# A change to a kernel

A Trainium2 kernel in Tile. Each change is traced through the code before it is run; then its result is given, and at the end why.

## The inputs

From the reference program:

~~~python
kernel_name = 'mk_gps_d1_gnn_r8_cf39e1'
~~~

The reference program's inputs, by name, type and shape:

~~~text
x: float32 [12500, 256]
src: int32 [200000]
dst: int32 [200000]
edge_weight: float32 [200000]
L0_gnn_W: float32 [256, 256]
L0_gnn_b: float32 [256]
L0_mix_Wqkv: float32 [1536, 256]
L0_mix_Wout: float32 [256, 512]
L0_mix_bout: float32 [256]
L0_ffn_gate_w: float32 [256, 8]
L0_ffn_gate_b: float32 [8]
L0_ffn_w1: float32 [8, 256, 1024]
L0_ffn_b1: float32 [8, 1024]
L0_ffn_w2: float32 [8, 1024, 256]
L0_ffn_b2: float32 [8, 256]
~~~

## The kernel

This version passes the check below. Parts that the changes do not touch are left out, as marked.

~~~python
from contextlib import ExitStack
import concourse.bass as bass
import concourse.tile as tile
from concourse import mybir
from concourse.bass import ds
from concourse._compat import with_exitstack
F32 = mybir.dt.float32
F32R = mybir.dt.float32r
BF = mybir.dt.bfloat16
I32 = mybir.dt.int32
AF = mybir.ActivationFunctionType
OP = mybir.AluOpType
AX = mybir.AxisListType
PSUM = bass.MemoryType.PSUM
DRAM = bass.MemoryType.DRAM
Off = bass.IndirectOffsetOnAxis
N, D, NE = 12500, 256, 200000
H, DH = 8, 64
E, F, CAP = 8, 1024, 1954
EPS = 1e-5
B = 115
NB = -(-N // B)
NL = N - (NB - 1) * B
NP = NB * B
R = 128
NT = -(-N // R)
RL = N - (NT - 1) * R
NS = -(-NB // 4) * 4
EB = 125
EC = NE // EB
CT = 16
NCH = EC // CT
RC = 48
CH = (0, 16, 46, NCH)
TB = (0, 2, 6, 16)
LCAP = TB[-1] * 128
# ... lines 37 to 43 stand in the diff
RBR = NOJOB + JR
W = 4
WAVES = (6, 9, 13, 17, 22)
WEND = 10
HOT = 4096.0
BIG = 1.0e6
FMAX = 3.4028234663852886e38
MAGIC = 12582912.0
@with_exitstack
def gps_layer(ctx: ExitStack, tc: tile.TileContext, x, src, dst, ew, gW, gb, Wqkv, Wout, bout,
              gate_w, gate_b, w1, b1, w2, b2, out):
    nc = tc.nc
    V, S, G, T, SY = nc.vector, nc.scalar, nc.gpsimd, nc.tensor, nc.sync
    ctx.enter_context(tc.manual_schedule())
    cst = ctx.enter_context(tc.tile_pool(name="cst", bufs=1))
    dram = ctx.enter_context(tc.tile_pool(name="dram", bufs=1, space=DRAM))
    xn_d = dram.tile([NT * R, D], F32, name="xn_d")
    h_d = dram.tile([NP, D], F32, name="h_d")
    b1_d = dram.tile([E, 128, F // 128], F32, name="b1_d")
    b2_d = dram.tile([E, 2, D], F32, name="b2_d")
    xt_d = dram.tile([NT, 128, 4 * R], F32, name="xt_d")
    L_d = dram.tile([LRR // RC, 2 * RC], F32, name="L_d")
    rb_d = dram.tile([RBR, RW], F32, name="rb_d")
# ... lines 67 to 70 left out
    ident = cst.tile([128, 128], F32, name="ident")
    V.tensor_scalar(ident, dif, 0.0, None, op0=OP.is_equal)
    identb = cst.tile([128, 128], BF, name="identb")
    V.tensor_copy(identb, ident)
    lows = cst.tile([128, 128], BF, name="lows")
    V.tensor_scalar(lows, dif, 0.0, None, op0=OP.is_gt)
    V.scalar_tensor_tensor(lows, identb, HOT, lows, op0=OP.mult, op1=OP.add)
    lowi = cst.tile([128, 128], BF, name="lowi")
    V.tensor_scalar(lowi, dif, 0.0, None, op0=OP.is_ge)
# ... lines 80 to 84 left out
    V.tensor_copy(io4, iof[:, :, None].to_broadcast([128, 128, 4]))
    ut_i = cst.tile([128, CT, CT + 1], I32, name="ut_i")
    G.iota(ut_i, pattern=[[-1, CT], [1, CT + 1]], base=0, channel_multiplier=0)
    U = cst.tile([128, CT, CT + 1], BF, name="U")
    V.tensor_scalar(U, ut_i, 0.0, None, op0=OP.is_gt)
    brow = cst.tile([2, 2, D], F32, name="brow")
    for k, a in enumerate((gb, bout)):
        SY.dma_start(brow[:, k], bcast(a, 2, D))
    V.tensor_add(brow[:, 0], brow[:, 0], brow[:, 1])
    bhl = cst.tile([2, D], F32R, name="bhl")
    bh = cst.tile([2, D], F32R, name="bh")
    V.tensor_copy(bh, brow[:, 0])
    first = cst.tile([2, 1], F32, name="first")
    V.tensor_copy(first, ident[:2, :1])
    V.tensor_tensor(brow[:, 1], brow[:, 0], bh, op=OP.subtract)
    V.tensor_tensor(brow[:, 0], bh, brow[:, 1], op=OP.subtract)
    V.scalar_tensor_tensor(bhl, brow[:, 0], first, brow[:, 1], op0=OP.mult, op1=OP.add)
    ones2 = cst.tile([2, 128], F32R, name="ones2")
    V.tensor_copy(ones2, onesb[:2])
    epsc = cst.tile([128, 1], F32, name="epsc")
    V.memset(epsc, EPS)
    nhot = cst.tile([128, 1], F32, name="nhot")
    V.memset(nhot, -HOT)
# ... lines 108 to 113 stand in the diff
            for c in range(2):
                T.matmul(p, lhs(h, c), rhs(k, c), start=(first and i == 0 and c == 0), stop=(last and i == 2 and c == 1))
    Mw = cst.tile([128, 2, 2, D], F32R, name="Mw")
    ga = ctx.enter_context(tc.tile_pool(name="ga", bufs=2))
    zr = ga.tile([128, 512], F32, name="zr", bufs=1)
    G.memset(zr, 0.0)
    def zero_fill(v):
        v = v.rearrange("a b -> (a b)").rearrange("(p q) -> p q", p=128)
        per = v.shape[1]
        for q in range(0, per, 512):
            n = min(per, q + 512) - q
            SY.dma_start(v[:, q:q + n], zr[:, :n])
            yield
    WgT = cst.tile([128, 2, 2, D], F32R, name="WgT")
    ecst = ctx.enter_context(ExitStack())
    ep = ecst.enter_context(tc.tile_pool(name="ep", bufs=1))
    key = ep.tile([EB, EC], F32, name="key")
    sbh = ep.tile([EB, EC], BF, name="sbh")
    wv = ep.tile([EB, EC], F32, name="wv")
    SY.dma_start(wv, ew.rearrange("(p c) -> p c", p=EB))
    with tc.tile_pool(name="ep0", bufs=1) as ep0:
        si = ep0.tile([EB, EC], I32, name="si")
        di = ep0.tile([EB, EC], I32, name="di")
        SY.dma_start(si, src.rearrange("(p c) -> p c", p=EB))
        SY.dma_start(di, dst.rearrange("(p c) -> p c", p=EB))
# ... lines 139 to 141 left out
        V.tensor_scalar(sb, sf, 1.0 / B, -(B - 1) / (2 * B), op0=OP.mult, op1=OP.add)
        V.tensor_scalar(sb, sb, MAGIC, None, op0=OP.add)
        V.tensor_scalar(sb, sb, MAGIC, None, op0=OP.subtract)
        V.tensor_copy(sbh, sb)
        V.scalar_tensor_tensor(sf, sb, -float(B), sf, op0=OP.mult, op1=OP.add)
        V.tensor_copy(key, di)
        V.scalar_tensor_tensor(key, key, 128.0, sf, op0=OP.mult, op1=OP.add)
# ... lines 149 to 170 left out
    def sort_one(c):
# ... lines 172 to 174 left out
        V.tensor_tensor(d["O"], io4[:EB, None, :NS].to_broadcast([EB, 4, NS, 4]), wide(sbh[:, cs], NS),
                        op=OP.is_equal)
    def sort_hot(c):
        d = C[c]
        d["pf"] = sps.tile([NS, CT + 1], F32, name="pq")
        for t in range(CT):
            T.matmul(d["pf"], d["O"][:, t // 4, :, t % 4], U[:EB, t, :], start=(t == 0), stop=(t == CT - 1))
        d["oi"] = so.tile([NS, 1], I32, name="oi", bufs=6)
        of = so.tile([NS, 1], F32, name="of")
        V.tensor_scalar(of, cnt[:, 0:1], float(LCAP), 2.0, op0=OP.min, op1=OP.mult)
        V.tensor_add(d["oi"], of, lbase)
    def sort_sum(c):
        d = C[c]
        pf = d.pop("pf")
        d["cc"] = so.tile([NS, CT], BF, name="cc")
        S.activation(d["cc"], pf[:, :CT], AF.Copy)
# ... lines 191 to 194 left out
    def sort_count(c, g):
        d = C[c]
        pc = d["pc", g] = sps.tile([EB, 4, NS], F32, name="pc")
        T.matmul(pc, lows[:EB, :EB], d["O"][:, g].rearrange("p s t -> p t s"), start=True, stop=False)
        for t in range(4):
            T.matmul(pc[:, t, :], d["cc"][:, 4 * g + t:4 * g + t + 1].to_broadcast([NS, EB]),
                     identb[:NS, :NS], start=False, stop=(t == 3))
    def sort_mask(c, g):
# ... lines 203 to 205 left out
        S.activation(d["cb"][:, g].rearrange("p s t -> p t s"), d.pop(("pc", g)), AF.Relu, bias=nhot[:EB])
    def sort_fold(c):
        d = C[c]
        cb = d.pop("cb")
        d["f2"] = so.tile([EB, 4, NS // 2, 4], BF, name="f2")
        V.tensor_tensor(d["f2"], cb[:, :, :NS // 2], cb[:, :, NS // 2:], op=OP.add)
    def sort_rank(c):
        d = C[c]
        f2 = d.pop("f2")
# ... lines 215 to 220 left out
    def sort_hit(c):
        d = C[c]
        d["R"] = so.tile([EB, 4, RC, 4], BF, name="R")
        V.tensor_tensor(d["R"], io4[:EB, None, :RC].to_broadcast([EB, 4, RC, 4]), wide(d["rk"], RC), op=OP.is_equal)
        d["Rm"] = so.tile([EB, 4, 4, RC, 2], F32, name="Rm")
    def sort_value(c, k):
        d = C[c]
        cs = slice(c * CT, (c + 1) * CT)
        V.tensor_tensor(d["Rm"][:, :, :, :, k], d["R"].rearrange("p g r t -> p g t r"),
                        (key, wv)[k][:, cs].rearrange("p (g t) -> p g t", t=4)[:, :, :, None].to_broadcast([EB, 4, 4, RC]),
                        op=OP.mult)
    def sort_wide(c, u):
# ... lines 233 to 236 left out
        S.activation(d["Of"][:, us].rearrange("p g t s -> p g s t"), d["O"][:, us], AF.Copy)
    def sort_place(c, u):
# ... lines 239 to 241 left out
        for t in range(4 * u, 4 * u + 4):
            T.matmul(d["pm"], d["Of"][:, u, t % 4, :], d["Rm"][:, u, t % 4], start=(t == 0), stop=(t == CT - 1))
    def sort_take(c):
        d = C[c]
        d["ms"] = so.tile([NS, RC, 2], F32, name="ms", bufs=3)
        S.activation(d["ms"], d.pop("pm"), AF.Copy)
    def sort_store(c):
        d = C.pop(c)
# ... lines 250 to 261 left out
    def sort_gen():
        for i in range(NCH + 3):
            for s, st in enumerate(STEPS):
                for f, back, *a in st:
                    if 0 <= i - back < NCH:
                        f(i - back, *a)
                yield (i - 2 if s >= 2 else i - 3), COST[s]
    sg = sort_gen()
    with tc.tile_pool(name="zp", bufs=2) as zp:
        xg, mv, rs, xn = {}, {}, {}, {}
        def ln_load(g):
            nb = min(4, NT - g)
            xg[g] = zp.tile([R, 4, D], F32, name="xg", bufs=3)
            if g + nb < NT:
                SY.dma_start(xg[g][:, :nb], x[g * R:(g + nb) * R].rearrange("(b p) d -> p b d", p=R))
                return
            V.memset(xg[g][:, nb - 1], 0.0)
            if nb > 1:
                SY.dma_start(xg[g][:, :nb - 1], x[g * R:(NT - 1) * R].rearrange("(b p) d -> p b d", p=R))
            SY.dma_start(xg[g][:RL, nb - 1], x[(NT - 1) * R:])
        def ln_stats(g):
            nb = min(4, NT - g)
            st = zp.tile([R, 4, 6], F32, name="st")
            mv[g] = zp.tile([R, 4, 2], F32, name="mv")
            for b in range(nb):
                V.bn_stats(st[:, b], xg[g][:, b])
            for b in range(nb):
                V.bn_aggr(mv[g][:, b], st[:, b])
            rs[g] = zp.tile([R, 2, 4], F32, name="rs")
            S.activation(rs[g][:, 0, :nb], mv[g][:, :nb, 1], AF.Sqrt, bias=epsc[:R])
        def ln_norm(g):
            nb = min(4, NT - g)
            r = rs.pop(g)
            V.reciprocal(r[:, 0, :nb], r[:, 0, :nb])
            V.scalar_tensor_tensor(r[:, 1, :nb], mv.pop(g)[:, :nb, 0], -1.0, r[:, 0, :nb], op0=OP.mult, op1=OP.mult)
            xn = zp.tile([R, 4, D], F32, name="xn")
            for b in range(nb):
                S.activation(xn[:, b], xg[g][:, b], AF.Identity, bias=r[:, 1, b:b + 1], scale=r[:, 0, b:b + 1])
            xg.pop(g)
            SY.dma_start(xn_d[g * R:(g + nb) * R].rearrange("(b p) d -> p b d", p=R), xn[:, :nb])
        def ln_gen():
            ln_load(0)
            ln_load(4)
            for g in range(0, NT + 4, 4):
                if g < NT:
                    ln_stats(g)
                yield
                if 0 <= g - 4 < NT:
                    ln_norm(g - 4)
                if g + 8 < NT:
                    ln_load(g + 8)
                yield
        zg = ln_gen()
        next(zg)
        for a, v in ((wg, gW.rearrange("(a p) c -> p a c", p=128)), (wo, Wout.rearrange("(a p) c -> p a c", p=128)),
# ... lines 317 to 319 left out
            SY.dma_start(a, v)
        sdone0 = lns = 0
        for k, _ in sg:
# ... lines 323 to 325 left out
            while lns < 58 * sdone0 / (8 * CH[1]):
# ... lines 327 to 330 left out
    at = wcst.enter_context(tc.tile_pool(name="at", bufs=2, side="right"))
    aps = ctx.enter_context(tc.tile_pool(name="aps", bufs=1, space=PSUM))
    ml, gt, sel, acc, old = {}, {}, {}, {}, {}
    LEAD = 10
    now = dict(P=0.0, E=0.0, V=0.0, A=0.0)
    def spend(cost):
        for k, c in zip("EVA", cost):
            if c:
                now[k] = max(now[k], now["P"]) + c
    def fits(cost):
        return all(now[k] <= now["P"] + 1500 for k, c in zip("EVA", cost) if c)
# ... lines 342 to 353 left out
    def lists(k, q):
# ... lines 355 to 359 left out
        SY.dma_start(mt[:, :ng].rearrange("p a b c -> p a (b c)"), lv)
# ... lines 361 to 371 left out
    def fetch(k, i):
# ... lines 373 to 377 left out
        now["P"] = max(now["P"], now["E"] - 8000, now["V"] - 8000) + 1045
    def select(k, i):
# ... lines 380 to 382 left out
        V.tensor_scalar(sel[i], iof[:, :B], ml[k, "sl", q][:, j, t:t + 1], ml[k, "mt", q][:, j, t, 1:2],
                        op0=OP.is_equal, op1=OP.mult)
# ... lines 385 to 388 left out
    def load_old(k, p):
        if k and 2 * p < NB:
            old[p] = ga.tile([B, 2, D], F32, name="old")
            v, n = rows_of(h_d, p)
            SY.dma_start(old[p][:, :n], v)
    def keep(k, p):
        v, n = rows_of(h_d, p)
        e = ga.tile([B, 2, D], F32, name="new")
        a = acc.pop(p)
        if k:
            V.tensor_tensor(e[:, :n], a[:, :n], old.pop(p)[:, :n], op=OP.add)
            spend((0, 600, 0))
        else:
            S.activation(e[:, :n], a[:, :n], AF.Copy)
            spend((0, 0, 550))
        SY.dma_start(v, e[:, :n])
    def gather(k, beside):
# ... lines 406 to 414 left out
        for i in range(nt):
# ... lines 416 to 430 left out
            T.matmul(acc[p][:, t // tb], sel.pop(i), gt.pop(i), start=(t % tb == 0), stop=(t % tb == tb - 1))
# ... lines 432 to 437 left out
    def attn_gen():
        cent = wp.tile([128, 128], F32, name="cent")
        V.tensor_copy(cent, ident)
# ... lines 441 to 443 left out
        for a in range(8):
            p = aps.tile([128, 2, 128], F32, name="kvp")
            for c in range(2):
                T.matmul(p[:, c, :], wkv[:, a, c * 128:(c + 1) * 128], cent, start=True, stop=True)
            split(WkvT[:, 0, :, a * 128:(a + 1) * 128], WkvT[:, 1, :, a * 128:(a + 1) * 128], p)
            yield (440, 400, 400)
        for a in range(2):
            p = aps.tile([128, 2, 128], F32, name="kvp")
            for c in range(2):
                T.transpose(p[:, c, :], wg[:, a, c * 128:(c + 1) * 128], ident)
            split(WgT[:, 0, :, a * 128:(a + 1) * 128], WgT[:, 1, :, a * 128:(a + 1) * 128], p)
            yield (250, 400, 400)
        for a in range(4):
            p = aps.tile([128, 2, 128], F32, name="kvp")
            for c in range(2):
                T.transpose(p[:, c, :], wo[:, c, a * 128:(a + 1) * 128], ident)
            S.activation(WoT[:, a, :], p.rearrange("p a b -> p (a b)"), AF.Copy)
            yield (250, 0, 400)
        pb = aps.tile([128, 2, 128], F32, name="kvp")
        T.transpose(pb[:, 0, :64], b1r, ident[:64, :64])
        b1t = wp.tile([128, E, F // 128], F32, name="b1t")
        S.activation(b1t.rearrange("p a b -> p (a b)"), pb[:, 0, :64], AF.Copy)
        SY.dma_start(b1_d.rearrange("e p f -> p e f"), b1t)
        b2h = wp.tile([E, 2, D], F32R, name="b2h")
        split(b2h[:, 0], b2h[:, 1], b2r)
        SY.dma_start(b2_d, b2h.bitcast(F32))
        yield (150, 300, 500)
        dots = aps.tile([128, 4, 128], F32, name="dots")
        xa, xt, sq, kv, ss = {}, {}, {}, {}, {}
        def load(b):
            xa[b] = at.tile([R, D], F32, name="xa", bufs=4)
            SY.dma_start(xa[b], xn_d[b * R:(b + 1) * R])
        def turn(b):
            p = px[b] = aps.tile([128, 2, R], F32, name="kvp") if "x" not in px else px["x"].tile(
                [128, 2, R], F32, name="py" if b % 2 else "pl")
            a = xa.pop(b)
            for c in range(2):
                T.transpose(p[:, c, :], a[:, c * 128:(c + 1) * 128], ident)
            xt[b] = at.tile([128, 2, 2, R], F32R, name="axt", bufs=3)
            S.activation(xt[b][:, 0], p, AF.Copy)
# ... lines 484 to 490 stand in the diff
            p = (px["x"] if u and "x" in px else aps).tile([R, 512], F32, name="kvp")
            mul3(p, lambda h, c: xt[b][:, h, c, :], lambda h, c: WkvT[:, h, c, u * 512:(u + 1) * 512])
            S.activation(sq[b][:, u * 8:u * 8 + 8, :].rearrange("p a b -> p (a b)"), p, AF.Square)
            S.activation(kv[b][:, u], p, AF.Copy)
        def var(b):
            ss[b] = at.tile([R, 16], F32, name="ss")
            V.tensor_reduce(ss[b], sq.pop(b), axis=AX.X, op=OP.add)
            V.tensor_scalar(ss[b], ss[b], 1.0 / DH, EPS, op0=OP.mult, op1=OP.add)
            V.tensor_tensor(ss[b][:, :8], ss[b][:, :8], ss[b][:, 8:], op=OP.mult)
            S.activation(ss[b][:, :8], ss[b][:, :8], AF.Sqrt)
        def scale(b):
            s = ss.pop(b)
            V.reciprocal(s[:, :8], s[:, :8])
            v = kv[b][:, 1].rearrange("p (a b) -> p a b", a=8)
            V.tensor_tensor(v, v, s[:, :8, None].to_broadcast([R, 8, DH]), op=OP.mult)
        def dot(b, hh):
            for h in hh:
                hs = slice(h * 128, h * 128 + 128)
                T.matmul(dots[:, h, :], kv[b][:, 0, hs], kv[b][:, 1, hs], start=(b == 0 and h == 0),
                         stop=(b == NT - 1 and h == 3), skip_group_check=True)
        def is_tile(b):
            return 0 <= b < NT
        load(0)
        load(1)
        for i in range(NT + 3):
            if i + 2 < NT:
                load(i + 2)
            if is_tile(i):
# ... lines 519 to 525 stand in the diff
            if is_tile(i - 2):
                var(i - 2)
            if is_tile(i - 3):
# ... lines 529 to 535 stand in the diff
            if is_tile(i - 3):
                dot(i - 3, (2, 3))
            yield (440, 650, 0)
        db = at.tile([128, 4, 128], F32, name="sq")
        V.memset(db, 0.0)
        for u in range(2):
            us = slice(u * 64, u * 64 + 64)
            S.activation(db[us, :, us], dots[us, :, us], AF.Copy, scale=1.0 / N)
        Tt = at.tile([128, 4, D], F32, name="kv", bufs=3)
        yield (0, 0, 0)
        for h in range(4):
            p = aps.tile([128, D], F32, name="kvp")
            T.matmul(p, db[:, h, :], Wq[:, h, :], start=True, stop=True)
            S.activation(Tt[:, h, :], p, AF.Copy)
            yield (440, 0, 0)
        for c in range(2):
            p = aps.tile([128, D], F32, name="kvp")
            for h in range(4):
                T.matmul(p, Tt[:, h, c * 128:(c + 1) * 128], WoT[:, h, :], start=(h == 0), stop=(h == 3))
            split(Mw[:, 0, c, :], Mw[:, 1, c, :], p)
            yield (1750, 300, 300)
    ag = Stream(attn_gen())
    zrg = zero_fill(rb_d)
    left = [8 * (CH[k + 1] + 2) + 3 for k in range(3)]
    sdone = [sdone0]
    def beside_sort(k, i, n):
# ... lines 562 to 564 left out
        while sdone[0] < w0 + (w1 - w0) * (i + 1) / n:
            sdone[0] += 1
            spend(next(sg, (0, (0, 0, 0)))[1])
        while not ag.done and fits((1, 1, 1)):
# ... lines 569 to 576 left out
    V.tensor_scalar(ov[:, 0:1], cnt[:, 1:2], float(RC), None, op0=OP.is_gt)
    V.tensor_scalar(ov[:, 1:2], cnt[:, 0:1], float(LCAP), None, op0=OP.is_gt)
    po = sps.tile([2, NS], F32, name="pq")
    T.matmul(po, ov, ident[:NS, :NS], start=True, stop=True)
    o1 = so.tile([2, 1], F32, name="o1")
    V.tensor_reduce(o1, po, axis=AX.X, op=OP.max)
    po2 = sps.tile([1, 2], F32, name="pq")
    T.matmul(po2, o1, ident[:2, :2], start=True, stop=True)
    o2 = so.tile([1, 1], F32, name="o2")
    V.tensor_reduce(o2, po2, axis=AX.X, op=OP.max)
# ... lines 587 to 590 left out
    with tc.If(badv > 0):
        with tc.tile_pool(name="fb", bufs=1) as fb, tc.tile_pool(name="fbp", bufs=1, space=PSUM) as fbp:
# ... lines 593 to 595 left out
            with tc.For_i(0, EC) as i:
# ... lines 597 to 599 left out
                for t, a in ((s_i, src), (d_i, dst), (w_i, ew)):
                    SY.dma_start(t, a.rearrange("(c p) -> c p", p=EB)[ds(i, 1), :].rearrange("c p -> p c"))
                m = fb.tile([EB, D], F32, name="m")
                G.indirect_dma_start(out=m, out_offset=None, in_=xn_d[:, :], in_offset=Off(ap=d_i[:, :1], axis=0))
                V.tensor_scalar(m, m, w_i, None, op0=OP.mult)
# ... lines 605 to 607 left out
                T.matmul(pe, s_f.to_broadcast([EB, EB]), ident[:EB, :EB], start=True, stop=True)
                eq = fb.tile([EB, EB], F32, name="eq")
                V.tensor_scalar(eq, pe, s_f, None, op0=OP.is_equal)
                pq = fbp.tile([EB, D], F32, name="pq")
                T.matmul(pq, eq, m, start=True, stop=True)
                low = fb.tile([EB, EB], F32, name="low")
                V.tensor_scalar(low, dif[:EB, :EB], 0.0, None, op0=OP.is_lt)
                V.tensor_tensor(low, low, eq, op=OP.mult)
                du = fb.tile([EB, 1], F32, name="du")
                V.tensor_reduce(du, low, axis=AX.X, op=OP.add)
                V.tensor_scalar(du, du, BIG, None, op0=OP.mult)
# ... lines 619 to 621 left out
                G.indirect_dma_start(out=cur, out_offset=None, in_=h_d[:, :], in_offset=Off(ap=s_i[:, :1], axis=0))
                V.tensor_add(cur, cur, pq)
                G.indirect_dma_start(out=h_d[:, :], out_offset=Off(ap=w_x[:, :1], axis=0), in_=cur, in_offset=None,
                                     bounds_check=N - 1, oob_is_err=False)
    rp = ctx.enter_context(tc.tile_pool(name="rp", bufs=2))
    cps = ctx.enter_context(tc.tile_pool(name="cps", bufs=1, space=PSUM))
    px["x"] = cps
    gwt = rp.tile([128, 2, E], F32, name="gwt", bufs=1)
    SY.dma_start(gwt, gate_w.rearrange("(a p) e -> p a e", p=128))
    gbt = rp.tile([128, E], F32, name="gbt", bufs=1)
    SY.dma_start(gbt, bcast(gate_b, 128, E))
    rev = rp.tile([128, E], F32, name="rev", bufs=1)
    V.tensor_scalar(rev, iof[:, :E], -1.0, float(E), op0=OP.mult, op1=OP.add)
    lim = rp.tile([128, E], F32, name="lim", bufs=1)
    V.tensor_scalar(lim, iof[:, :E], float(ES), float(CAP), op0=OP.mult, op1=OP.add)
    base = rp.tile([128, E], F32, name="base", bufs=1)
    V.tensor_scalar(base, iof[:, :E], float(ES), -1.0, op0=OP.mult, op1=OP.add)
    tok = rp.tile([128, 1], F32, name="tok", bufs=1)
    G.iota(tok, pattern=[[1, 1]], base=1, channel_multiplier=1, allow_small_or_imprecise_dtypes=True)
    there = rp.tile([128, 1], F32, name="there", bufs=1)
    V.tensor_scalar(there, tok, float(RL), None, op0=OP.is_le)
    RG = 4
# ... lines 644 to 649 stand in the diff
        return a[:, :, None].to_broadcast([R, RG, E])
    def bce(a):
        return a[:R, None, :].to_broadcast([R, RG, E])
    def nr(q):
        return min(RG, NT - q * RG)
    def load_pair(i):
        A["xt", i] = rp.tile([128, 2, 2, 2, R], F32R, name="xt", bufs=3)
        SY.dma_start(A["xt", i].rearrange("p b h a r -> p b (h a r)").bitcast(F32),
                     xt_d[2 * i:2 * i + 2].rearrange("b p f -> p b f"))
        for k, v in (("h", h_d), ("e", x)):
            e = A[k, i] = rp.tile([R, 2, D], F32, name=k, bufs=3)
            if 2 * i + 2 < NT:
                SY.dma_start(e, v[2 * i * R:(2 * i + 2) * R].rearrange("(b p) d -> p b d", p=R))
                continue
            V.memset(e[:, 1], 0.0)
            SY.dma_start(e[:, 0], v[2 * i * R:(2 * i + 1) * R])
            SY.dma_start(e[:RL, 1], v[(2 * i + 1) * R:N])
    def turn_h(i):
        h = A.pop(("h", i))
        p = A["ph", i] = cps.tile([128, 2, 2, R], F32, name="pl")
# ... lines 670 to 678 stand in the diff
        py = A["py", i]
        xt, ht = A["xt", i], A["ht", i]
        mul3(py[:, b], lambda h, c: xt[:, b, h, c, :], lambda h, c: Mw[:, h, c, :], last=False)
        mul3(py[:, b], lambda h, c: ht[:, h, b, c, :], lambda h, c: WgT[:, h, c, :], first=False, last=False)
        T.matmul(py[:, b], ones2[:, :R], bhl, start=False, stop=True)
# ... lines 684 to 721 stand in the diff
    def logit(i):
        pl = A["pl", i] = aps.tile([R, 2, E], F32, name="dots")
        lt = A.pop(("lt", i))
        for b in range(2):
            for c in range(2):
                T.matmul(pl[:, b], lt[:, b, c, :], gwt[:, c, :], start=(c == 0), stop=(c == 1))
    def bias(i):
        q, j = i // 2, i % 2 * 2
        if j == 0:
            A["lg", q] = rp.tile([R, RG, E], F32, name="lg")
            if nr(q) < RG:
                V.memset(A["lg", q], 0.0)
        V.tensor_tensor(A["lg", q][:, j:j + 2], A.pop(("pl", i)), bce(gbt)[:, :2], op=OP.add)
    def soft(q):
        lg = A["lg", q]
        mx = rp.tile([R, RG], F32, name="mx")
        V.tensor_reduce(mx, lg, axis=AX.X, op=OP.max)
        V.tensor_tensor(lg, lg, bc(mx), op=OP.subtract)
# ... lines 740 to 746 stand in the diff
        V.reciprocal(sm, sm)
        V.tensor_tensor(lg, lg, bc(sm), op=OP.mult)
        V.tensor_reduce(pr, lg, axis=AX.X, op=OP.max)
        V.tensor_tensor(t3, lg, bc(pr), op=OP.is_equal)
        V.tensor_tensor(t3, t3, bce(rev), op=OP.mult)
        V.tensor_reduce(sm, t3, axis=AX.X, op=OP.max)
        oh = A["oh", q] = rp.tile([R, RG, E], F32, name="oh", bufs=3)
        V.tensor_tensor(oh, bce(rev), bc(sm), op=OP.is_equal)
        if q == NG - 1:
            n = nr(q)
            V.tensor_scalar(oh[:, n - 1], oh[:, n - 1], there[:R], None, op0=OP.mult)
            if n < RG:
                V.memset(oh[:, n:], 0.0)
        ohb = A["ohb", q] = rp.tile([R, 2 * RG + 1, E], BF, name="ohb")
        V.memset(ohb, 0.0)
        V.tensor_copy(ohb[:, RG:2 * RG], oh)
    def place(q):
        ohb = A.pop(("ohb", q))
        pp = A["pp", q] = aps.tile([R, RG + 1, E], F32, name="dots")
        T.matmul(pp, lowi[:R, :R], ohb[:, RG:], start=True, stop=False)
        for d in range(1, RG + 1):
            T.matmul(pp, onesb[:R, :R], ohb[:, RG - d:2 * RG + 1 - d], start=False, stop=(d == RG))
    def slot(q):
        pp, oh, row = A.pop(("pp", q)), A.pop(("oh", q)), A["row", q]
        t3 = rp.tile([R, RG, E], F32, name="t4")
        s = rp.tile([R, RG], F32, name="rsl")
        e_ = rp.tile([R, RG], F32, name="rsm")
        V.tensor_tensor(t3, pp[:, :RG], bce(base), op=OP.add)
        V.tensor_tensor(base[:R], base[:R], pp[:, RG], op=OP.add)
        V.tensor_tensor(t3, t3, oh, op=OP.mult)
        V.tensor_reduce(s, t3, axis=AX.X, op=OP.add)
        V.tensor_tensor(t3, oh, bce(lim), op=OP.mult)
        V.tensor_reduce(e_, t3, axis=AX.X, op=OP.add)
        V.tensor_tensor(e_, s, e_, op=OP.is_ge)
# ... lines 781 to 787 stand in the diff
        if not (0 <= q < NG and j < nr(q)):
            return
        G.indirect_dma_start(out=rb_d[:, :], out_offset=Off(ap=A["si", q][:, j:j + 1], axis=0),
                             in_=A["row", q][:, j], in_offset=None, bounds_check=NOJOB - 1, oob_is_err=False)
        now["P"] += 1045
# ... lines 793 to 799 stand in the diff
            return kept[0] * B >= min(N, 2 * (i + 1) * R) or kept[0] == NB
        for i in range(2):
            while not ready(i):
                yield None
            load_pair(i)
            yield (0, 0, 0)
        for i in range(npair + 1):
# ... lines 807 to 833 stand in the diff
                yield None
            for k in range(2 * q, min(2 * q + 2, npair)):
                turn(k)
                yield (500, 0, 0)
                turned(k)
                yield (0, 0, 600)
                logit(k)
                yield (120, 0, 0)
                bias(k)
            soft(q)
            yield (0, 400, 100)
            pick(q)
            yield (0, 1000, 0)
            place(q)
            yield (200, 0, 0)
            slot(q)
            yield (0, 1000, 0)
            sends.extend((q, j) for j in range(nr(q)))
    done = rp.tile([1, E], F32, name="done", bufs=1)
    V.memset(done, 0.0)
    incl = rp.tile([1, E, E], F32, name="incl", bufs=1)
    V.tensor_tensor(incl, iof[:1, :E, None].to_broadcast([1, E, E]), iof[:1, None, :E].to_broadcast([1, E, E]),
                    op=OP.is_ge)
    est = rp.tile([1, E], F32, name="est", bufs=1)
    V.tensor_scalar(est, iof[:1, :E], float(ES), -1.0, op0=OP.mult, op1=OP.add)
    def todo(counts, last):
        av, fl = rp.tile([1, E], F32, name="av"), rp.tile([1, E], F32, name="fl")
        V.tensor_tensor(av, counts, est, op=OP.subtract)
        if last:
            V.tensor_scalar(av, av, float(CAP), float(JR - 1), op0=OP.min, op1=OP.add)
        else:
            V.tensor_scalar(fl, av, float(CAP), float(JR - 1), op0=OP.is_ge, op1=OP.mult)
            V.scalar_tensor_tensor(av, av, float(CAP), fl, op0=OP.min, op1=OP.add)
        V.tensor_scalar(av, av, 1.0 / JR, -(JR - 1) / (2.0 * JR), op0=OP.mult, op1=OP.add)
        V.tensor_scalar(av, av, MAGIC, None, op0=OP.add)
        V.scalar_tensor_tensor(av, av, MAGIC, done, op0=OP.subtract, op1=OP.subtract)
        return av
    def choose(counts, n, last):
        def t(name, *sh):
            return rp.tile([1, *sh], F32, name=name)
        av = todo(counts, last)
        pr, cm, ej, tj, dj = t("pr", E), t("cm", W, E), t("ej", W), t("tj", W), t("dj", W)
        x3 = t("x3", E, E)
        w3 = t("w3", W, E)
        V.tensor_tensor(x3, incl, av[:, None, :].to_broadcast([1, E, E]), op=OP.mult)
        V.tensor_reduce(pr, x3, axis=AX.X, op=OP.add)
        jj = iof[:1, :W]
        V.tensor_tensor(cm, pr[:, None, :].to_broadcast([1, W, E]), jj[:, :, None].to_broadcast([1, W, E]), op=OP.is_le)
        V.tensor_reduce(ej, cm, axis=AX.X, op=OP.add)
        V.tensor_tensor(w3, cm, pr[:, None, :].to_broadcast([1, W, E]), op=OP.mult)
        V.tensor_reduce(tj, w3, axis=AX.X, op=OP.max)
        V.tensor_tensor(w3, ej[:, :, None].to_broadcast([1, W, E]), iof[:1, None, :E].to_broadcast([1, W, E]), op=OP.is_equal)
        V.tensor_tensor(w3, w3, done[:, None, :].to_broadcast([1, W, E]), op=OP.mult)
        V.tensor_reduce(dj, w3, axis=AX.X, op=OP.add)
        V.tensor_tensor(dj, dj, tj, op=OP.subtract)
        V.tensor_tensor(dj, dj, jj, op=OP.add)
        job = rp.tile([1, 2, W], I32, name="job", bufs=3)
        V.tensor_scalar(tj, ej, float(ES), None, op0=OP.mult)
        V.scalar_tensor_tensor(tj, dj, float(JR), tj, op0=OP.mult, op1=OP.add)
        V.tensor_scalar(job[:, 0], tj, float(NOJOB), None, op0=OP.min)
        V.tensor_scalar(job[:, 1], ej, float(E - 1), None, op0=OP.min)
        V.tensor_tensor(pr, pr, av, op=OP.subtract)
        V.tensor_scalar(pr, pr, -1.0, float(n), op0=OP.mult, op1=OP.add)
        V.tensor_scalar(pr, pr, 0.0, None, op0=OP.max)
        V.tensor_tensor(pr, pr, av, op=OP.min)
        V.tensor_tensor(done, done, pr, op=OP.add)
        spend((0, 2200, 0))
        return job
    JB = {}
    fx = {}
    def job_load(n, job, k):
        rv = nc.sync.value_load(job[0:1, 0, k:k + 1], min_val=0, max_val=NOJOB)
        ev = nc.sync.value_load(job[0:1, 1, k:k + 1], min_val=0, max_val=E - 1)
        xp = fx["pool"]
        rt = xp.tile([128, 2, RW], F32, name="rt", bufs=3)
        SY.dma_start(rt, rb_d[ds(rv, JR)].rearrange("(a p) c -> p a c", p=128))
        b1t = xp.tile([128, 8], F32, name="b1t", bufs=3)
        SY.dma_start(b1t, b1_d[ds(ev, 1)].rearrange("e p f -> p (e f)"))
        b2t = xp.tile([2, D], F32R, name="b2t", bufs=3)
        SY.dma_start(b2t.bitcast(F32), b2_d[ds(ev, 1)].rearrange("e h d -> (e h) d"))
        JB[n] = dict(rt=rt, ev=ev, b1=b1t, b2=b2t)
    def w_load(n, k, p):
        j = JB[n]
        t = j["ws", k, p] = fx["pool"].tile([128, 2, 256], F32, name="ws", bufs=6)
        if k == 1:
            SY.dma_start(t, w1[ds(j["ev"], 1), :, p * 256:p * 256 + 256].rearrange("e (a p) f -> p (e a) f", p=128))
        else:
            SY.dma_start(t, w2[ds(j["ev"], 1), p * 256:p * 256 + 256].rearrange("e (a p) d -> p (e a) d", p=128))
    def w_part(n, k, p, lo):
        j = JB[n]
        if k == 1:
            if p == 0 and not lo:
                j["w1"] = fx["pool"].tile([128, 2, 2, F], F32R, name="w1h", bufs=1)
            w = j["w1"][:, :, :, p * 256:p * 256 + 256]
        else:
            if p == 0 and not lo:
# ... lines 930 to 947 stand in the diff
    def job_up(n, p):
        j = JB[n]
        if p == 0:
            j["h"] = fx["pool"].tile([128, 2, 8, JR], F32R, name="hT", bufs=1)
        j["ph", p] = ph = (cps if p % 2 else aps).tile([128, 2, JR], F32, name="kvp")
        for u in range(2):
            f = 2 * p + u
            mul3(ph[:, u], lambda h, c: j["w1"][:, h, c, f * 128:(f + 1) * 128],
                 lambda h, c: j["x"][:, h, c].rearrange("p i r -> p (i r)"))
    def h_part(n, p, lo):
        j = JB[n]
        fs = slice(2 * p, 2 * p + 2)
        if not lo:
            hf = j["hf", p] = fx["pool"].tile([128, 2, JR], F32, name="hf", bufs=3)
            for u in range(2):
                S.activation(hf[:, u], j["ph", p][:, u], AF.Relu, bias=j["b1"][:, 2 * p + u:2 * p + u + 1])
        half(lo, j["h"][:, 0, fs], j["h"][:, 1, fs], j["hf", p])
    def job_down(n, p):
        j = JB[n]
        if p == 0:
            j["py"] = cps.tile([128, 2, D], F32, name="jy")
        for i in range(2):
            if p == 0:
                T.matmul(j["py"][:, i], ones2, j["b2"], start=(i == 0), stop=False, skip_group_check=True)
            for f in (2 * p, 2 * p + 1):
                for h, w in HL:
                    T.matmul(j["py"][:, i], j["h"][:, h, f, i * 128:i * 128 + 128], j["w2"][:, w, f, :], start=False,
                             stop=(p == 3 and i == 1 and f == 7 and (h, w) == HL[-1]), skip_group_check=True)
    def y_part(n):
# ... lines 977 to 983 stand in the diff
        y, rt = j["y"][:, i], j["rt"][:, i]
        if i == 0:
# ... lines 986 to 993 stand in the diff
        V.tensor_scalar(v, y, -FMAX, -1.0e4, op0=OP.is_lt, op1=OP.mult)
        V.tensor_tensor(u, u, v, op=OP.add)
# ... lines 996 to 1002 stand in the diff
                             bounds_check=N - 1, oob_is_err=False)
        now["P"] += 1045
        if i:
            del JB[n]
    def jobs(n0, n1, load):
        def is_job(n):
            return n0 <= n < n1
        while not load(n0):
            yield None
        yield (0, 0, 0)
        for t in range(8 * n0 - 12, 8 * n1 + 5):
            n, s = divmod(t, 8)
            if is_job(n):
                if s < 4:
# ... lines 1017 to 1022 stand in the diff
            if r < 4 and is_job(m):
                w_part(m, 2, r, True)
            if r >= 4 and is_job(m + 1):
                w_part(m + 1, 1, r - 4, True)
            if s == 7 and is_job(n + 1):
                x_part(n + 1, True)
            m, r = divmod(t - 2, 8)
            if r < 4 and is_job(m):
                h_part(m, r, True)
            last = n == n1
            if s in (1, 3) and n - 2 in JB:
                for i in range(2) if last else (s == 3,):
                    job_put(n - 2, int(i))
            if last and s in (1, 2) or not last and s in (4, 7) and is_job(n - 1):
                job_out(n - 1, int(s in (2, 7)))
            if last and s in (3, 4):
                job_put(n - 1, s - 3)
            yield (1400, 1300, 0)
            if s < 4 and is_job(n):
                w_part(n, 2, s, False)
            if s >= 4 and is_job(n + 1):
                w_part(n + 1, 1, s - 4, False)
            if s == 6 and is_job(n + 1):
                x_part(n + 1, False)
            m, r = divmod(t - 1, 8)
            if r < 4 and is_job(m):
                h_part(m, r, False)
            if s == 0 and is_job(n - 1):
                y_part(n - 1)
            if s == 7 and is_job(n + 2):
                load(n + 2)
            m, r = divmod(t + 4, 8)
            if r < 4 and is_job(m):
                w_load(m, 2, r)
            if r >= 4 and is_job(m + 1):
                while not load(m + 1):
                    yield None
                w_load(m + 1, 1, r - 4)
            yield (0, 0, 1350)
    NJ = W * len(WAVES) + WEND
    def job_gen():
        wave = None
        got = 0
        def load(n):
            nonlocal got, wave
            if n in JB:
                return True
            if n == got:
                k = n // W
                q = sent[0]
                if q < (WAVES[k] if k < len(WAVES) else NG):
                    return False
                w = min(W, NJ - n)
                wave = choose(snap[q - 1], w, q == NG)
                got += w
            job_load(n, wave, n % W)
            return True
        yield from jobs(0, NJ, load)
    streams = [Stream(f()) for f in (row_gen, route_gen, job_gen)]
    def work(limit):
        n = 0
        while n < limit and fits((1, 1, 1)):
            n += 1
            if not ag.done:
                if ag.step():
                    continue
                if ag.done:
                    wcst.close()
# ... lines 1091 to 1098 stand in the diff
            return
    def beside_second(i, n):
        kept[0] = max(0, (i - 1) // (2 * (TB[3] - TB[2])) * 2)
        work(4)
    gather(2, beside_second)
    kept[0] = NB
    while sends or not all(g.done for g in streams):
        now["P"] += 1045
        work(4)
    av = todo(base[:1], True)
    nl = rp.tile([1, 1], F32, name="nl")
    V.tensor_reduce(nl, av, axis=AX.X, op=OP.add)
    V.tensor_scalar(nl, nl, 1.0 / W, (W - 1) / (2.0 * W), op0=OP.mult, op1=OP.add)
    V.tensor_scalar(nl, nl, MAGIC, None, op0=OP.add)
    nw = rp.tile([1, 1], I32, name="nw")
    V.tensor_scalar(nw, nl, MAGIC, None, op0=OP.subtract)
    nv = nc.values_load(nw[0:1, 0:1], min_val=0, max_val=E * (CAP // JR + 1) // W)
    with tc.For_i(0, nv):
        wave = choose(base[:1], W, True)
        def load(n):
            if n not in JB:
                job_load(n, wave, n)
            return True
# ... lines 1122 to 1140 left out
~~~

## The check

Each version is built for the chip and then run in the instruction-level simulator with its race detector on. The run must end, and the outputs must be finite and agree with the reference within bounds. A version can fail by a data race, a semaphore race, a deadlock, NaN or inf, wrong values, a read of memory that it has not written, or a refusal by the build. The simulator fills memory that was never written with NaN and refuses most reads of bytes that still belong to an earlier tile. Tile gives a tile its slot at its first write; tiles of one tag take their slots in the order in which the code first writes them, while other ready work may be reordered; a deadlock over slots is found when the kernel is built.

## Change 1, to the kernel above

~~~diff
--- before.py
+++ after.py
@@ -37,7 +37,7 @@
 LROW = LCAP + RC
 LRR = -(-NS * LROW // (64 * RC)) * 64 * RC
 GB = 12
-RW = 2 * D + 2
+RW = D + 4
 ES = 2048
 JR = 256
 NOJOB = E * ES
@@ -108,6 +108,11 @@
     def split(hi, lo, v):
         S.activation(hi, v, AF.Copy)
         V.tensor_tensor(lo, v, hi, op=OP.subtract)
+    def half(lo, h, l, v):
+        if lo:
+            V.tensor_tensor(l, v, h, op=OP.subtract)
+        else:
+            S.activation(h, v, AF.Copy)
     HL = ((0, 0), (0, 1), (1, 0))
     def mul3(p, lhs, rhs, first=True, last=True):
         for i, (h, k) in enumerate(HL):
@@ -484,7 +489,7 @@
         def low(b):
             V.tensor_tensor(xt[b][:, 1], px.pop(b), xt[b][:, 0], op=OP.subtract)
             SY.dma_start(xt_d[b], xt[b].rearrange("p h a r -> p (h a r)").bitcast(F32))
-        def half(b, u):
+        def project(b, u):
             if u == 0:
                 kv[b] = at.tile([R, 2, 512], F32, name="kv", bufs=3)
                 sq[b] = at.tile([R, 16, DH], F32, name="sq")
@@ -519,7 +524,7 @@
                 turn(i)
                 yield (250, 0, 300)
             if is_tile(i - 1):
-                half(i - 1, 0)
+                project(i - 1, 0)
             if is_tile(i):
                 low(i)
             yield (1330, 340, 1050)
@@ -529,7 +534,7 @@
                 dot(i - 3, (0, 1))
             yield (440, 1300, 100)
             if is_tile(i - 1):
-                half(i - 1, 1)
+                project(i - 1, 1)
             yield (1330, 0, 1050)
             if is_tile(i - 2):
                 scale(i - 2)
@@ -644,6 +649,7 @@
     NG = -(-NT // RG)
     A = {}
     snap = {}
+    when = {}
     sent = [0]
     kept = [0]
     def bc(a):
@@ -670,9 +676,10 @@
         for b in range(2):
             for c in range(2):
                 T.transpose(p[:, b, c, :], h[:, b, c * 128:(c + 1) * 128], ident)
-    def turned_h(i):
-        ht = A["ht", i] = rp.tile([128, 2, 2, 2, R], F32R, name="ht")
-        split(ht[:, 0], ht[:, 1], A.pop(("ph", i)))
+    def turned_h(i, lo):
+        if not lo:
+            A["ht", i] = rp.tile([128, 2, 2, 2, R], F32R, name="ht")
+        half(lo, A["ht", i][:, 0], A["ht", i][:, 1], A["ph", i])
     def mix(i, b):
         if b == 0:
             A["py", i] = cps.tile([R, 2, D], F32, name="py")
@@ -684,38 +691,38 @@
     def stat(i):
         q, j = i // 2, i % 2 * 2
         if j == 0:
-            A["row", q] = rp.tile([R, RG, RW], F32, name="row", bufs=3)
-            A["mv", q] = rp.tile([R, RG, 2], F32, name="rmv", bufs=3)
+            A["row", q] = rp.tile([R, RG, RW], F32, name="row", bufs=4)
         row = A["row", q]
-        V.tensor_tensor(row[:, j:j + 2, D:2 * D], A.pop(("py", i)), A.pop(("e", i)), op=OP.add)
+        V.tensor_tensor(row[:, j:j + 2, :D], A.pop(("py", i)), A.pop(("e", i)), op=OP.add)
         st = rp.tile([R, 2, 6], F32, name="rst")
         for b in range(2):
-            V.bn_stats(st[:, b], row[:, j + b, D:2 * D])
+            V.bn_stats(st[:, b], row[:, j + b, :D])
         for b in range(2):
-            V.bn_aggr(A["mv", q][:, j + b], st[:, b])
+            V.bn_aggr(row[:, j + b, D:D + 2], st[:, b])
         if j + 2 == nr(q):
             n = nr(q)
             A["rs", q] = rp.tile([R, RG], F32, name="rrs")
-            S.activation(A["rs", q][:, :n], A["mv", q][:, :n, 1], AF.Sqrt, bias=epsc[:R])
+            S.activation(A["rs", q][:, :n], row[:, :n, D + 1], AF.Sqrt, bias=epsc[:R])
     def keep_rows(q):
         row, n = A["row", q], nr(q)
         if q == NG - 1:
             n -= 1
-            SY.dma_start(out[(NT - 1) * R:], row[:RL, n, D:2 * D])
-        SY.dma_start(out[q * RG * R:(q * RG + n) * R].rearrange("(b p) d -> p b d", p=R), row[:, :n, D:2 * D])
+            SY.dma_start(out[(NT - 1) * R:], row[:RL, n, :D])
+        SY.dma_start(out[q * RG * R:(q * RG + n) * R].rearrange("(b p) d -> p b d", p=R), row[:, :n, :D])
     def norm(q):
-        rs, mv, row = A.pop(("rs", q)), A.pop(("mv", q)), A["row", q]
+        rs, row = A.pop(("rs", q)), A["row", q]
         n = nr(q)
-        V.reciprocal(rs[:, :n], rs[:, :n])
+        V.reciprocal(row[:, :n, D + 1], rs[:, :n])
+        nrm = A["nrm", q] = rp.tile([R, RG, D], F32, name="nrm")
         for j in range(n):
-            V.tensor_scalar(row[:, j, :D], row[:, j, D:2 * D], mv[:, j, 0:1], rs[:, j:j + 1],
+            V.tensor_scalar(nrm[:, j], row[:, j, :D], row[:, j, D:D + 1], row[:, j, D + 1:D + 2],
                             op0=OP.subtract, op1=OP.mult)
     def turn(i):
         q, j = i // 2, i % 2 * 2
         p = A["pt", i] = aps.tile([128, 2, 2, R], F32, name="dots")
         for b in range(2):
             for c in range(2):
-                T.transpose(p[:, b, c, :], A["row", q][:, j + b, c * 128:(c + 1) * 128], ident)
+                T.transpose(p[:, b, c, :], A["nrm", q][:, j + b, c * 128:(c + 1) * 128], ident)
     def turned(i):
         A["lt", i] = rp.tile([128, 2, 2, R], F32, name="lt")
         S.activation(A["lt", i], A.pop(("pt", i)), AF.Copy)
@@ -740,7 +747,7 @@
         S.activation(lg, lg, AF.Exp)
     def pick(q):
         lg, row = A.pop(("lg", q)), A["row", q]
-        pr = row[:, :, 2 * D]
+        pr = row[:, :, D + 2]
         sm = rp.tile([R, RG], F32, name="sm")
         t3 = rp.tile([R, RG, E], F32, name="t3")
         V.tensor_reduce(sm, lg, axis=AX.X, op=OP.add)
@@ -781,7 +788,7 @@
         si = A["si", q] = rp.tile([R, RG], I32, name="rsi", bufs=3)
         V.scalar_tensor_tensor(si, e_, BIG, s, op0=OP.mult, op1=OP.add)
         for j in range(RG):
-            V.tensor_scalar(row[:, j, 2 * D + 1:2 * D + 2], tok[:R], float((q * RG + j) * R), None, op0=OP.add)
+            V.tensor_scalar(row[:, j, D + 3:D + 4], tok[:R], float((q * RG + j) * R), None, op0=OP.add)
         snap[q] = rp.tile([1, E], F32, name="snap", bufs=3)
         V.tensor_copy(snap[q], base[:1])
     def send(q, j):
@@ -793,7 +800,9 @@
         if j == nr(q) - 1:
             del A["si", q], A["row", q]
             sent[0] = q + 1
+            when[q] = now["P"]
     npair = NT // 2
+    LAG = 12000
     normed = [0]
     def row_gen():
         def ready(i):
@@ -807,27 +816,32 @@
             if i < npair:
                 turn_h(i)
                 yield (500, 0, 0)
-                turned_h(i)
+                turned_h(i, False)
             if i:
                 mix(i - 1, 1)
-                yield (1400, 600, 600)
+                yield (1400, 0, 600)
                 if i + 1 < npair:
                     while not ready(i + 1):
                         yield None
                     load_pair(i + 1)
-                while (i - 1) // 2 > sent[0] + 2:
+                q = (i - 1) // 2 - 4
+                while q >= 0 and not (q in when and when[q] + LAG <= now["P"]):
                     yield None
+            if i < npair:
+                turned_h(i, True)
+            if i:
                 stat(i - 1)
                 yield (0, 2100, 100)
             if i < npair:
                 mix(i, 0)
-                yield (1400, 0, 0)
+                yield (1400, 600, 0)
             if i and (i % 2 == 0 or i == npair):
                 norm((i - 1) // 2)
                 keep_rows((i - 1) // 2)
                 normed[0] += 1
                 yield (0, 1300, 100)
     sends = []
+    due = [0]
     def route_gen():
         for q in range(NG):
             while normed[0] <= q:
@@ -930,18 +944,20 @@
                 j["w2"] = fx["pool"].tile([128, 2, 8, D], F32R, name="w2h", bufs=1)
             w = j["w2"][:, :, 2 * p:2 * p + 2]
         half(lo, w[:, 0], w[:, 1], j["ws", k, p])
-    def half(lo, h, l, v):
-        if lo:
-            V.tensor_tensor(l, v, h, op=OP.subtract)
-        else:
-            S.activation(h, v, AF.Copy)
+    def job_norm(n):
+        j = JB[n]
+        rt = j["rt"]
+        nrm = j["nrm"] = fx["pool"].tile([128, 2, D], F32, name="jn", bufs=1)
+        for i in range(2):
+            V.tensor_scalar(nrm[:, i], rt[:, i, :D], rt[:, i, D:D + 1], rt[:, i, D + 1:D + 2],
+                            op0=OP.subtract, op1=OP.mult)
     def job_turn(n):
         j = JB[n]
         j["x"] = fx["pool"].tile([128, 2, 2, 2, 128], F32R, name="xe")
         p = j["px"] = cps.tile([128, 2, 2, 128], F32, name="kvp")
         for i in range(2):
             for c in range(2):
-                T.transpose(p[:, c, i, :], j["rt"][:, i, c * 128:(c + 1) * 128], ident)
+                T.transpose(p[:, c, i, :], j["nrm"][:, i, c * 128:(c + 1) * 128], ident)
     def x_part(n, lo):
         j = JB[n]
         half(lo, j["x"][:, 0], j["x"][:, 1], j["px"])
@@ -977,7 +993,7 @@
         j = JB[n]
         j["y"] = fx["pool"].tile([128, 2, D], F32, name="y", bufs=1)
         for i in range(2):
-            S.activation(j["y"][:, i], j["py"][:, i], AF.Copy, scale=j["rt"][:, i, 2 * D:2 * D + 1])
+            S.activation(j["y"][:, i], j["py"][:, i], AF.Copy, scale=j["rt"][:, i, D + 2:D + 3])
     def job_out(n, i):
         j = JB[n]
         xp = fx["pool"]
@@ -986,8 +1002,8 @@
             j["u"] = xp.tile([128, 2, D], F32, name="u", bufs=1)
             j["tj"] = xp.tile([128, 2], I32, name="tj")
             ti = xp.tile([128, 2], F32, name="ti")
-            V.tensor_scalar(ti, j["rt"][:, :, 2 * D + 1], 0.0, BIG, op0=OP.is_equal, op1=OP.mult)
-            V.scalar_tensor_tensor(j["tj"], j["rt"][:, :, 2 * D + 1], -1.0, ti, op0=OP.add, op1=OP.add)
+            V.tensor_scalar(ti, j["rt"][:, :, D + 3], 0.0, BIG, op0=OP.is_equal, op1=OP.mult)
+            V.scalar_tensor_tensor(j["tj"], j["rt"][:, :, D + 3], -1.0, ti, op0=OP.add, op1=OP.add)
         u = j["u"][:, i]
         V.tensor_scalar(u, y, FMAX, 1.0e4, op0=OP.is_gt, op1=OP.mult)
         v = xp.tile([128, D], F32, name="v", bufs=1)
@@ -996,7 +1012,7 @@
         fin = xp.tile([128, D], I32, name="v", bufs=1)
         V.tensor_scalar(fin, y, 0.0, 0.0, op0=OP.mult, op1=OP.is_equal)
         V.copy_predicated(u, fin, y)
-        V.tensor_tensor(u, u, rt[:, D:2 * D], op=OP.add)
+        V.tensor_tensor(u, u, rt[:, :D], op=OP.add)
     def job_put(n, i):
         j = JB[n]
         G.indirect_dma_start(out=out, out_offset=Off(ap=j["tj"][:, i:i + 1], axis=0), in_=j["u"][:, i], in_offset=None,
@@ -1017,6 +1033,8 @@
                     job_up(n, s)
                 else:
                     job_down(n, s - 4)
+            if s == 4 and is_job(n + 1):
+                job_norm(n + 1)
             if s == 5 and is_job(n + 1):
                 job_turn(n + 1)
             m, r = divmod(t - 1, 8)
@@ -1091,8 +1109,9 @@
                     fx["stack"] = ctx.enter_context(ExitStack())
                     fx["pool"] = fx["stack"].enter_context(tc.tile_pool(name="xp", bufs=2, side="right"))
                 continue
-            if sends:
+            if sends and now["P"] >= due[0]:
                 send(*sends.pop(0))
+                due[0] = now["P"] + 3000
             for g in streams:
                 if not g.done and fits((1, 1, 1)):
                     g.step()
~~~

### Trace

1. Hunks in order.
- `RW = D + 4`: row 514 -> 260 words. Touches `rb_d`, `row`, `rt`.
- `half(lo, h, l, v)` moves to the top of the kernel. The attention stream's local `half(b, u)` becomes `project`, with both calls renamed.
- `when = {}` is added. `turned_h` splits into a high part (ScalarE) and a low part (VectorE) on tag `ht` and PSUM tag `pl`.
- `stat`: `row` gets `bufs=4`, `rmv` goes, mean and variance land in `row[:, j, D:D+2]`.
- `norm`: the reciprocal goes to column D+1, and the normalised rows go to new tag `nrm` (two slots by default). `turn` reads `nrm`.
- Probability moves to column D+2, token to D+3.
- `send` records `when[q]`. `row_gen` waits for group g-4 to be sent and `LAG = 12000` more, in place of `sent[0] + 2`.
- `job_norm` is new, with tag `jn`, one slot. `job_turn` reads it. `y_part` and `job_out` use the new columns.
- `work`: sends are spaced by `due`.

2. Shapes. NT = 98, NG = 25, npair = 49, last group nr = 2. RBR = 16384 + 256 = 16640 and 16640*260/128 = 33800, a whole number, so `zero_fill` still covers `rb_d`, its last piece being 8 words wide. Space per partition: `row` goes from 3*8224 = 24672 bytes to 4*4160 = 16640; `nrm` adds 2*4096 = 8192, and `rmv` leaves. `rt` goes from 3*4112 to 3*2080 bytes, and `jn` adds 2048. Growth is close to zero in `rp` and negative in `xp`.

3. Are all 260 columns of a sent row written? 0..255 by the `tensor_tensor` in `stat`; 256, 257 by `bn_aggr`; 257 again by `V.reciprocal(row[:, :n, D + 1], rs[:, :n])`; 258 by `V.tensor_reduce(pr, lg, ...)` through the strided view; 259 in `slot`. In group 24 only j = 0, 1 get columns 0..257, and `if not (0 <= q < NG and j < nr(q))` refuses the rest. The Sqrt reads the variance before the reciprocal replaces it, through `rs`, a tracked dependency. Each sent row is whole.

4. Values. `norm` computes (row - mean)*rstd from per-partition fp32 scalars, as before. `job_norm` repeats the same operation on the copied row, so the expert sees the same numbers. An empty slot of `rb_d` is zeros: (0 - 0)*0 = 0, probability 0, token 0 -> BIG, dropped by `bounds_check=N - 1`. The final add uses `rt[:, :D]`, now the residual. The layout change agrees at every reader printed.

5. `turned_h`. `turned_h(i, False)` makes `ht`. `mix(i - 1, 1)` reads the previous `ht`, a different slot of two. Later `turned_h(i, True)` reads `A["ph", i]` and `ht[:, 0]`, then `mix(i, 0)` reads both halves. For i = 0 there is no mix before it, and the low part still precedes `mix(0, 0)`. For i = 49 both are skipped. The next `pl` tile is first written in `turn_h(i + 1)`, after the low part in code. PSUM is read by ScalarE and then VectorE with the high part as a true dependency between them, so they do not overlap.

6. `half` scope. It is defined before `attn_gen` and `w_part`; with the local one renamed, nothing shadows it. `job_norm(n + 1)` at s = 4 precedes `job_turn(n + 1)` at s = 5. The first trip starts at t = 8*n0 - 12, so n = n0 - 2 and s = 4; n0 reaches `job_norm` at t = 8*n0 - 4, with `rt` loaded by `load(n0)`. Later jobs load at s = 7 of two jobs earlier, or, if that `load` returns False, at s = 0 of the job before. `jn` with one slot: its transposes come one trip later, before the next write eight trips on.

7. `row` slots. The first write of group g needs the sends of g - 4 in code. `q = (i - 1) // 2 - 4` with `q in when` guarantees that before `stat`, for both pairs. When g < 4 four free slots serve. No cycle there.

8. `nrm` slots. `norm(g)` needs the `turn` reads of g - 2. Could `norm(g)` be traced first? The gate promises only that g - 4 was sent, so nothing structural forbids it; `turn(g - 2)` written later would sit behind `bias` work queued on VectorE after `norm(g)` through the single `dots` slot, a cycle. Pacing then decides. Route takes 10 steps a group and has its second `turn` at step 4; row takes 9 steps.

9. First trips. `norm(2)` comes 18 row steps after `norm(0)` and needs 4 route steps. `norm(3)` comes after 27 and needs 14. Row goes first in `for g in streams`; its (0, 2100, 100) step makes `fits` false for route, and heavy 1400 steps sometimes do. About five route steps per nine row steps gives 10 and 15. Enough, thinly, even if row runs at full rate.

10. Later trips. The gate opens 12000 after the last send of g - 4. The four sends are each at least 3000 apart plus 1045, so `slot(g - 4)` lies some 24000, over twenty passes, behind. Seven more row steps separate the gate from `norm(g)`. Route needs 14 steps from the start of g - 3. While row yields `None` it spends nothing, and route comes before jobs. During the last gather `kept` also limits row: 230 rows per 20 tiles, about 46000 per group. That leaves ample time for route. After the gather little remains. The step costs of the gather are partly left out, so this closes as likely rather than proved.

11. `snap`, three slots. `choose(snap[q - 1], ...)` reads the last sent group; spaced sends let route lead. `slot(g)` must not precede a read with sent = g - 2 if the tiles of g - 3, g - 2 and g - 1 are then all still to be read. `slot(g)` comes at least 12000 plus 7 row and 10 route steps, near 29000, after `when[g - 4]`, while g - 3 is sent near 17000 and g - 2 near 33000. A read in that small gap would be needed exactly then; under the `kept` limit the sends catch up. A narrow window, not shown to be hit.

12. Termination. `when[q] + LAG <= now["P"]` and `due` grow true because the final loop adds 1045 each turn. The last sends precede `sent[0] = NG`, so the jobs finish. The indirect DMAs keep their order by tile tracking.

13. Weighing: layout, values and job order agree. The riskiest access is the first write of `nrm` for group g against the transposes of g - 2; it rests on `when[q] + LAG <= now["P"]` and the paced sends, which leave route time. The forecast is a pass, with a build-time slot deadlock as the main alternative.

Verdict before the run: it passes the check (chance of passing: 66 in 100).

### Result

The version deadlocked.

~~~text
DeadlockException: Deadlock detected!
Tile nrm_24973 (needed by I-24974, InstTensorScalarPtr from kernel.py::718) is waiting for a slot of tag 'nrm' (without tag= or offset=, a tile's tag is its name) of pool 'rp' (bufs=2); all of that tag's slots are held by nrm_24591, nrm_24784.
Tile g_25079 (needed by I-25082, InstDMACopy from kernel.py::381) is waiting for a slot of tag 'g' (without tag= or offset=, a tile's tag is its name) of pool 'ga' (bufs=12); all of that tag's slots are held by g_24880, g_24903, g_24913, g_24922, g_24944, g_24965, g_24979, g_24986, g_25003, g_25025, g_25046, g_25067.
Tile e_25126 (needed by I-25127, InstDMACopy from kernel.py::668) is waiting for a slot of tag 'e' (without tag= or offset=, a tile's tag is its name) of pool 'rp' (bufs=3); all of that tag's slots are held by e_24837, e_24933, e_25036.
If the tiles on a line above must be live at the same time, raise bufs= for their tag or give some of them another tag.
  line 1156, in kernel: with tile.TileContext(nc) as tc:
~~~

## Trying a fix

Step 8's cycle: `nrm_24973` finds both `nrm` slots held by `nrm_24591` and `nrm_24784`; pacing failed. `norm` must follow the group g-2 turns in code. The g-4 gate likewise does not ensure that `rsi` (three slots, four groups unsent) and `snap` (three slots, five groups still readable) have slots enough.

~~~diff
--- before.py
+++ after.py
@@ -786,9 +786,9 @@
         V.tensor_reduce(e_, t3, axis=AX.X, op=OP.add)
         V.tensor_tensor(e_, s, e_, op=OP.is_ge)
-        si = A["si", q] = rp.tile([R, RG], I32, name="rsi", bufs=3)
+        si = A["si", q] = rp.tile([R, RG], I32, name="rsi", bufs=4)
         V.scalar_tensor_tensor(si, e_, BIG, s, op0=OP.mult, op1=OP.add)
         for j in range(RG):
             V.tensor_scalar(row[:, j, D + 3:D + 4], tok[:R], float((q * RG + j) * R), None, op0=OP.add)
-        snap[q] = rp.tile([1, E], F32, name="snap", bufs=3)
+        snap[q] = rp.tile([1, E], F32, name="snap", bufs=5)
         V.tensor_copy(snap[q], base[:1])
     def send(q, j):
@@ -837,4 +837,6 @@
                 yield (1400, 600, 0)
             if i and (i % 2 == 0 or i == npair):
+                while ("nrm", (i - 1) // 2 - 2) in A:
+                    yield None
                 norm((i - 1) // 2)
                 keep_rows((i - 1) // 2)
@@ -855,4 +857,5 @@
                 yield (120, 0, 0)
                 bias(k)
+            del A["nrm", q]
             soft(q)
             yield (0, 400, 100)
~~~

The key of group g-2 leaves `A` only after both its turns are in code, so the first write of `nrm` for g always follows the last reads of its slot. Route needs only `normed[0]`, already past g-2, so the two waits cannot lock each other. `rsi` and `snap` grow by about 96 bytes per partition, a small space risk. A hidden order fault in the left-out lines is the main doubt. Chance of passing: 84 in 100.

The patched version passed the check.

The pass, with the wider `rsi` and `snap` in place, bears out that ordering `norm` behind the g-2 turns cures the reported deadlock; the patched version was not run on a chip. The "must" in the cause holds for two slots: four would fit the sent gate. The key leaves `A` after `bias`, slightly later than the transposes need. The wider `rsi` and `snap` follow from the gate's bound; no run tested either alone.

## Why change 1 failed

Deciding rule, from the code and the message: with both of two slots held, a tile's first write waits until one of them is free, here for the last read of the tile two groups back, so that read must not itself wait for work queued behind the write. Here a `turn(g - 2)` written after `norm(g)` can do so: its `dots` tile waits for a `bias` that is queued on VectorE behind `norm(g)`. For `nrm` those reads are the transposes in `turn`. The gate `q = (i - 1) // 2 - 4` proves only that g - 4 was sent, and for g = 2 and 3 it gates nothing. Before the change the normalised rows lived in `row`, whose gate counted sends to match its three slots.

On a chip. The build stops while the instructions are being ordered, so no program exists and nothing reaches a chip.

The trace in hindsight. Step 8 asked the right question and named a possible cycle. Steps 9 and 10 then closed it by pacing: "Enough, thinly" and "ample time". The ratio of "five route steps per nine row steps" was derived from no line, and the margins it gave, 10 against 4 and 15 against 14, depended on it.

The printed `work` loop promises no such ratio. Row stands first in `streams`, each stream steps only if `fits((1, 1, 1))`, and one step may spend the allowance. Step 10 turned modelled time since `slot(g - 4)` into route steps for g - 3 and g - 2, which no line links.

The counts of 9 row and 10 route steps a group hold, as does about 24000 for the spaced sends plus `LAG`. The gate before `stat`, read against the two default slots, was enough: it bounds the sends of g - 4, not the turns of g - 2.

Step 13 forecast a pass on that pacing. Step 11's doubt about `snap` rests on the same kind of pacing, and `rsi` with three slots was not examined. The patched version widens both, but no run shows that either would have failed.

To carry over. When a change gives data a new tag with its own slot count, check that some program-order condition puts the last reader of the tile `bufs` generations back before each new first write, or that a reader written later waits for nothing queued behind that write. A cost-model pace is no such condition, and a gate counted for another tag's slots is one only if its bound also fits this tag's slots. When a gate is loosened, recount every tag that relied on it.
